# A change to a kernel

A Trainium2 kernel in Tile for eight cores. Each change is traced through the code before it is run; then its result is given, and at the end why.

## The inputs

From the reference program:

~~~python
kernel_name = 'mk_macaron_d1_jaxref_r8_86c20f'
~~~

The reference program's inputs, by name, type and shape, before any split over the cores:

~~~text
L0_attn_x: bfloat16 [4, 512, 512]
L0_attn_Wqkv: bfloat16 [512, 384]
L0_attn_bqkv: bfloat16 [384]
L0_attn_Wo: bfloat16 [128, 512]
L0_attn_bo: bfloat16 [512]
L0_ffn_router_w: bfloat16 [512, 16]
L0_ffn_router_b: bfloat16 [16]
L0_ffn_router_bias: bfloat16 [16]
L0_ffn_ew1: bfloat16 [16, 512, 128]
L0_ffn_eb1: bfloat16 [16, 128]
L0_ffn_ew2: bfloat16 [16, 512, 128]
L0_ffn_eb2: bfloat16 [16, 128]
L0_ffn_ew3: bfloat16 [16, 128, 512]
L0_ffn_eb3: bfloat16 [16, 512]
L0_ffn_sw1: bfloat16 [512, 256]
L0_ffn_sb1: bfloat16 [256]
L0_ffn_sw2: bfloat16 [512, 256]
L0_ffn_sb2: bfloat16 [256]
L0_ffn_sw3: bfloat16 [256, 512]
L0_ffn_sb3: bfloat16 [512]
~~~

## The kernel

This version passes the check below.

~~~python
import concourse.bass as bass
from concourse import mybir
from concourse.libnrt import ArmIdentity, get_dma_mask_from_physical, logical_to_physical_core_id
import ml_dtypes
import numpy as np
BF = mybir.dt.bfloat16
F32 = mybir.dt.float32
U32 = mybir.dt.uint32
ALU = mybir.AluOpType
ACT = mybir.ActivationFunctionType
AX = mybir.AxisListType
ET = mybir.EngineType
CORE = (ET.PE, ET.Activation, ET.DVE)
E = 16
D = 512
NBASE = 3
NEAR = 8
LEVELS = ((3,), (4,), (5,), (6,), (7,), (8, 9), (10, 11), (12, 13, 14, 15))
def input_shard_spec():
    return {"L0_attn_x": (("core_a", "core_b"), "hbm", None)}
def kernel(tc, ins, outs):
    nc = tc.nc
    out = outs[0]
    g = {k[3:]: v for k, v in ins.items()}
    with (
        tc.sbuf_pool(name="const", bufs=1) as cp,
        tc.sbuf_pool(name="work", bufs=2) as wp,
        tc.sbuf_pool(name="big", bufs=1) as bp,
        tc.psum_pool(name="ps", bufs=2) as pp,
        tc.manual_schedule(engines=set(CORE)),
    ):
        x0 = [bp.tile([128, D], BF, name=f"x0_{j}") for j in range(2)]
        xv = g["attn_x"][0, :, :].rearrange("(p j) d -> j p d", j=2)
        nc.sync.dma_start(out=x0[0][:], in_=xv[0])
        nc.scalar.dma_start(out=x0[1][:], in_=xv[1])
        rb = cp.tile([128, E], BF, name="rb")
        nc.scalar.dma_start(out=rb[:], in_=g["ffn_router_b"][:].partition_broadcast(128))
        rbias = cp.tile([128, E], BF, name="rbias")
        nc.scalar.dma_start(out=rbias[:], in_=g["ffn_router_bias"][:].partition_broadcast(128))
        cst = np.zeros((128, 273), dtype=np.float32)
        cst[:, :128] = np.eye(128)
        cst[:, 128:144] = np.arange(16)
        cst[:, 144] = np.arange(128)
        cst[:, 145:273] = 2 * np.eye(128)
        ident = cp.tile([128, 273], BF, name="ident")
        nc.scalar.dma_start(out=ident[:], in_=nc.inline_tensor(cst.astype(ml_dtypes.bfloat16), name="cst")[:, :])
        nc.scalar.preload_act_table_set("exp_and_others")
        rw = cp.tile([128, 4, E], BF, name="rw")
        nc.sync.dma_start(out=rw[:], in_=g["ffn_router_w"][:, :].rearrange("(p k) e -> p k e", k=4))
        sw1 = cp.tile([128, 4, 256], BF, name="sw1")
        sw2 = cp.tile([128, 4, 256], BF, name="sw2")
        sw3 = cp.tile([128, 2, D], BF, name="sw3")
        sb = cp.tile([128, 2, 2], BF, name="sb")
        eb12 = cp.tile([16, 2, 128], BF, name="eb12")
        nc.sync.dma_start(out=eb12[:, 0, :], in_=g["ffn_eb1"][:, :])
        nc.sync.dma_start(out=eb12[:, 1, :], in_=g["ffn_eb2"][:, :])
        nc.sync.dma_start(out=sw1[:], in_=g["ffn_sw1"][:, :].rearrange("(p k) i -> p k i", k=4))
        nc.sync.dma_start(out=sw2[:], in_=g["ffn_sw2"][:, :].rearrange("(p k) i -> p k i", k=4))
        mhalf = cp.tile([128, 2], F32, name="mhalf")
        nc.gpsimd.memset(mhalf[:], -0.5)
        b3 = cp.tile([17, D], BF, name="b3")
        rows = cp.tile([1, 384], BF, name="rows")
        wqkv = cp.tile([128, 4, 384], BF, name="wqkv")
        wo = cp.tile([128, D], BF, name="wo")
        bo = cp.tile([128, D], BF, name="bo")
        nc.gpsimd.dma_start(out=sb[:, 0, :], in_=g["ffn_sb1"][:].rearrange("(p k) -> p k", k=2))
        nc.gpsimd.dma_start(out=sb[:, 1, :], in_=g["ffn_sb2"][:].rearrange("(p k) -> p k", k=2))
        ones = cp.tile([128, 512], BF, name="ones")
        nc.vector.memset(ones[:], 1.0)
        gT = cp.tile([17, 256], BF, name="gT")
        nc.vector.memset(gT[:], 1.0)
        w1 = [cp.tile([128, 4, 128], BF, name=f"w1_{s}") for s in range(E)]
        w2 = [cp.tile([128, 4, 128], BF, name=f"w2_{s}") for s in range(E)]
        w3 = [cp.tile([128, D], BF, name=f"w3_{s}") for s in range(E)]
        w3l = [bp.tile([128, D], BF, name=f"w3l{i}") for i in range(2)]
        hT = {k: bp.tile([128, 256], BF, name="h%s%d" % k) for k in [("s", 0), ("s", 1)] + [("e", i) for i in range(NBASE)]}
        for i in range(NBASE, E):
            hT["e", i] = hT["e", NBASE - 1]
        iota = ident[:, 128:144]
        scale = 128 ** -0.5
        def warm(n):
            wt = pp.tile([128, 512], F32, name="wt", tag="hp", bufs=4)
            for _ in range(n):
                nc.tensor.matmul(wt[:], ones[:, 0:128], ones[:], start=True, stop=True)
        def stats(x, mv):
            st = wp.tile([128, 6], F32, name="st", tag="st")
            nc.vector.bn_stats(st[:], x[:])
            return lambda: nc.vector.bn_aggr(mv, st[:])
        def layernorm_T(xt, eps, stats_fill=None, fill=None, n_warm=0):
            mv = wp.tile([128, 2, 2], F32, name="mv", tag="mv")
            xT = wp.tile([128, 4, 256], BF, name="xT", tag="xT")
            aggr = [stats(xt[j], mv[:, j, :]) for j in range(2)]
            for a in aggr:
                a()
            rstd = wp.tile([128, 2], F32, name="rstd", tag="rstd")
            nmr = wp.tile([128, 1], F32, name="nmr", tag="nmr")
            ve = wp.tile([128, 2], F32, name="ve", tag="ve")
            nc.vector.tensor_scalar(ve[:], mv[:, :, 1], eps, None, ALU.add)
            pw = nc.gpsimd.tensor_tensor(rstd[:], ve[:], mhalf[:], ALU.pow)
            more = stats_fill(pw) if stats_fill else None
            nc.vector.scalar_tensor_tensor(nmr[:], mv[:, 0, 0:1], -1.0, rstd[:, 0:1], ALU.mult, ALU.mult)
            xn = [wp.tile([128, D], BF, name=f"xn{j}", tag=f"xn{j}") for j in range(2)]
            tp = [pp.tile([128, 4, 128], BF, name="tp", tag="misc", bufs=2) for j in range(2)]
            nc.vector.tensor_scalar(xn[1][:], xt[1][:], mv[:, 1, 0:1], rstd[:, 1:2], ALU.subtract, ALU.mult)
            nc.scalar.activation(xn[0][:], xt[0][:], ACT.Identity, bias=nmr[:], scale=rstd[:, 0:1])
            if more:
                more()
            if fill:
                fill()
            warm(n_warm)
            for j in (1, 0):
                xk = xn[j][:].rearrange("t (p k) -> t k p", k=4)
                for k in range(4):
                    nc.tensor.transpose(tp[j][:, k, :], xk[:, k, :], ident[:, 0:128])
            nc.vector.tensor_copy(xT[:, :, 128:256], tp[1][:])
            nc.scalar.copy(xT[:, :, 0:128], tp[0][:])
            return xT
        order = cp.tile([128, E], U32, name="order")
        sbf = cp.tile([128, 4], F32, name="sbf")
        def sort(pw):
            sl = cp.tile([128, E], F32, name="sl")
            key = cp.tile([128, E], F32, name="key")
            left = cp.tile([128, E], F32, name="left")
            bm = cp.tile([128, 1], F32, name="bm")
            nc.vector.tensor_reduce(bm[:], rb[:], AX.X, ALU.max)
            nc.vector.tensor_scalar(bm[:], bm[:], -0.5, 5.0, ALU.mult, ALU.add)
            nc.scalar.activation(key[:], rb[:], ACT.Tanh, bias=bm[:], scale=0.5)
            nc.vector.scalar_tensor_tensor(key[:], key[:], 0.5, rbias[:], ALU.mult, ALU.add)
            nc.vector.max(sl[:, 0:8], key[:])
            nc.vector.max_index(order[:, 0:8], sl[:, 0:8], key[:])
            def fetch(s0):
                reg = nc.values_load_multi_w_load_instructions(order[0:1, s0:s0 + 8], engines=[ET.SP], min_val=0, max_val=E - 1,
                                                               skip_runtime_bounds_check_because="indices into a row of 16")[1]
                for i in range(8):
                    e, s = reg[i], s0 + i
                    nc.sync.dma_start(out=w1[s][:], in_=g["ffn_ew1"][bass.ds(e, 1), :, :].rearrange("e (p k) i -> p (e k) i", k=4))
                    nc.sync.dma_start(out=w2[s][:], in_=g["ffn_ew2"][bass.ds(e, 1), :, :].rearrange("e (p k) i -> p (e k) i", k=4))
                    nc.sync.dma_start(out=w3[s][:], in_=g["ffn_ew3"][bass.ds(e, 1), :, :].rearrange("e p d -> p (e d)"))
                    if s == 0:
                        nc.sync.dma_start(out=sw3[:], in_=g["ffn_sw3"][:, :].rearrange("(p k) i -> p k i", k=2))
            fetch(0)
            with tc.issue_after(pw.ins):
                nc.gpsimd.dma_start(out=b3[0:16, :], in_=g["ffn_eb3"][:, :])
                nc.gpsimd.dma_start(out=b3[16:17, :], in_=g["ffn_sb3"][:].unsqueeze(0))
                nc.gpsimd.dma_start(out=wqkv[:], in_=g["attn_Wqkv"][:, :].rearrange("(p k) i -> p k i", k=4))
                nc.gpsimd.dma_start(out=rows[:], in_=g["attn_bqkv"][:].unsqueeze(0))
                nc.gpsimd.dma_start(out=wo[:], in_=g["attn_Wo"][:, :])
                nc.gpsimd.dma_start(out=bo[:], in_=g["attn_bo"][:].partition_broadcast(128))
                nc.gpsimd.tensor_scalar(sbf[:, 0:2], sb[:, 0, :], 0.5, None, ALU.mult)
                nc.gpsimd.tensor_copy(sbf[:, 2:4], sb[:, 1, :])
            def rest():
                nc.vector.match_replace(left[:], sl[:, 0:8], key[:], -3.0e38)
                nc.vector.max(sl[:, 8:16], left[:])
                nc.vector.max_index(order[:, 8:16], sl[:, 8:16], left[:])
                fetch(8)
            return rest
        oh = cp.tile([16, 16], BF, name="oh")
        ohh = cp.tile([16, 16], BF, name="ohh")
        beyond = cp.tile([16, 16], BF, name="beyond")
        b12 = cp.tile([128, 2, 16], F32, name="b12")
        b1h = cp.tile([128, 16], F32, name="b1h")
        def slot_tables():
            nc.vector.tensor_tensor(oh[:], order[0:16, :], ident[0:16, 144:145].to_broadcast([16, 16]), ALU.is_equal)
            rank = cp.tile([16, 17], F32, name="rank")
            nc.vector.tensor_tensor(rank[:, 0:16], oh[:], iota[0:16, :], ALU.mult)
            nc.vector.tensor_scalar(ohh[:], oh[:], 0.5, None, ALU.mult)
            nc.vector.tensor_reduce(rank[:, 16:17], rank[:, 0:16], AX.X, ALU.add)
            nc.vector.tensor_scalar(beyond[:], iota[0:16, :], rank[:, 16:17], None, ALU.is_le)
        def bias_tables():
            nc.scalar.copy(b12[:], bps[:])
            nc.scalar.mul(b1h[:], bps[:, 0, :], 0.5)
        def ffn(xT, phases, finish=None, resid=None, resid2=None, fill=None):
            yp = [pp.tile([128, D], F32, name=f"yp{j}", tag=f"yp{j}", bufs=1) for j in range(2)]
            width = 128 * len(phases[0])
            hs = {}
            def cols(ph):
                return slice(ph * width, (ph + 1) * width)
            def first_layer(ph, kind, i):
                hp = pp.tile([128, 2, width], F32, name="hp", tag="hp", bufs=4)
                for m in range(2):
                    for k in range(4):
                        if kind == "s":
                            w = (sw1, sw2)[m][:, k, :].rearrange("p (q s) -> p s q", s=2)[:, i, :]
                        else:
                            w = (w1, w2)[m][i][:, k, :]
                        nc.tensor.matmul(hp[:, m, :], w, xT[:, k, cols(ph)], start=(k == 0), stop=(k == 3))
                hs[kind, i] = (hT[kind, i], sw3[:, i, :] if kind == "s" else w3[i][:])
                return hp
            def tanh(hp, bh):
                th = wp.tile([128, width], F32, name="th", tag="th", bufs=4)
                nc.scalar.activation(th[:], hp[:, 0, :], ACT.Tanh, bias=bh, scale=0.5)
                return th
            def gate_rows(ph, i):
                gb = pp.tile([128, width], F32, name="gb", tag="misc", bufs=2)
                nc.tensor.matmul(gb[:], ohh[:, i:i + 1].to_broadcast([16, 128]), gT[0:16, cols(ph)], start=True, stop=True)
                gs = wp.tile([128, width], F32, name="gs", tag="gs")
                nc.scalar.copy(gs[:], gb[:])
                return gs
            def combine(ph, i, hp, th, gb, meanwhile=None):
                t1 = wp.tile([128, width], F32, name="t1", tag="t1")
                t2 = wp.tile([128, width], F32, name="t2", tag="t2")
                nc.vector.scalar_tensor_tensor(t1[:], hp[:, 0, :], b12[:, 0, i:i + 1], gb, ALU.add, ALU.mult)
                nc.vector.scalar_tensor_tensor(t2[:], hp[:, 1, :], b12[:, 1, i:i + 1], t1[:], ALU.add, ALU.mult)
                if meanwhile:
                    meanwhile()
                nc.vector.scalar_tensor_tensor(hT["e", i][:, cols(ph)], th[:], 1.0, t2[:], ALU.add, ALU.mult)
            def project(kind, i, j):
                h, w = hs[kind, i]
                nc.tensor.matmul(yp[j][:], h[:, j * 128:(j + 1) * 128], w, start=False, stop=False)
            def b3_gate(j):
                nc.tensor.matmul(yp[j][:], gT[:, j * 128:(j + 1) * 128], b3[:], start=not resid, stop=False)
            lp = [pp.tile([128, E], F32, name="lp", tag="misc", bufs=2) for j in range(2)]
            sc = wp.tile([128, 2, E], F32, name="sc", tag="sc")
            i8 = wp.tile([128, 2, 8], U32, name="i8", tag="i8")
            nmx, ex, sm, rs, m8 = ([wp.tile([128, w], F32, name=f"{n}{j}", tag=f"{n}{j}") for j in range(2)]
                                   for n, w in (("nmx", 1), ("ex", E), ("sm", 1), ("rs", 1), ("m8", 8)))
            for j in range(2):
                for k in range(4):
                    nc.tensor.matmul(lp[j][:], xT[:, k, j * 128:(j + 1) * 128], rw[:, k, :], start=(k == 0), stop=False)
                nc.tensor.matmul(lp[j][:], ones[0:1, 0:128], rb[0:1, :], start=False, stop=True)
            for j in range(2):
                nc.vector.tensor_reduce(nmx[j][:], lp[j][:], AX.X, ALU.max, negate=True)
            for j in range(2):
                nc.scalar.activation(ex[j][:], lp[j][:], ACT.Exp, bias=nmx[j][:], accum_out=sm[j][:])
            early = [first_layer(0, "s", 0), first_layer(0, "s", 1)]
            for j in range(2):
                nc.vector.reciprocal(rs[j][:], sm[j][:])
            for j in range(2):
                nc.vector.scalar_tensor_tensor(sc[:, j, :], ex[j][:], rs[j][:], rbias[:], ALU.mult, ALU.add)
            for j in range(2):
                nc.vector.max(m8[j][:], sc[:, j, :])
            for j in range(2):
                nc.vector.max_index(i8[:, j, :], m8[j][:], sc[:, j, :])
            eq = wp.tile([128, 2, 2, E], BF, name="eq", tag="eq")
            for j in range(2):
                nc.vector.tensor_tensor(eq[:, j, :, :], i8[:, j, 0:2].unsqueeze(2).to_broadcast([128, 2, E]),
                                        iota.unsqueeze(1).to_broadcast([128, 2, E]), ALU.is_equal)
            mk = wp.tile([128, 2, E], BF, name="mk", tag="mk")
            nc.vector.tensor_tensor(mk[:], eq[:, :, 0, :], eq[:, :, 1, :], ALU.add)
            gate = wp.tile([128, 2, E], BF, name="gate", tag="gate")
            nc.vector.tensor_tensor(gate[:], mk[:], sc[:], ALU.mult)
            if fill:
                fill()
            if resid:
                for j in range(2):
                    nc.tensor.matmul(yp[j][:], ident[:, 145:273], resid[j][:], start=True, stop=False)
            early.append(first_layer(0, "e", 0))
            if len(phases) == 2:
                early.append(first_layer(0, "e", 1))
            gp = pp.tile([16, 256], BF, name="gp", tag="misc", bufs=2)
            for j in range(2):
                nc.tensor.transpose(gp[:, j * 128:(j + 1) * 128], gate[:, j, :], ident[:, 0:128])
            ce = pp.tile([16, 2], F32, name="ce", tag="misc", bufs=2)
            for ph, js in enumerate(phases):
                for j in js:
                    nc.tensor.matmul(ce[:, ph:ph + 1], mk[:, j, :], ones[:, 0:1], start=(j == js[0]), stop=(j == js[-1]))
            cb = wp.tile([16, 2], BF, name="cb", tag="cb")
            ctl = wp.tile([1, 2, 8], U32, name="ctl", tag="ctl")
            n_ph = len(phases)
            two = n_ph == 2
            def shared_early(i):
                th = tanh(early[i], sbf[:, i:i + 1])
                hb = wp.tile([128, width], F32, name="hb", tag="hb")
                nc.scalar.activation(hb[:], early[i][:, 0, :], ACT.Identity, bias=sbf[:, i:i + 1], scale=0.5)
                return th, hb
            if two:
                for ph in range(2):
                    nc.scalar.copy(w3l[ph][:], w3[2][:])
            for ph, js in enumerate(phases):
                u = [shared_early(0), shared_early(1)]
                if ph == 0:
                    nc.scalar.copy(gT[0:16, :], gp[:])
                    th0 = tanh(early[2], b1h[:, 0:1])
                if resid2 and ph == 0:
                    nc.scalar.copy(resid2[0][0][:], resid2[1][0][:])
                for i in range(2):
                    t = wp.tile([128, width], F32, name="t2", tag="t2")
                    nc.vector.scalar_tensor_tensor(t[:], early[i][:, 1, :], sbf[:, 2 + i:3 + i], u[i][1][:], ALU.add, ALU.mult)
                    nc.vector.scalar_tensor_tensor(hT["s", i][:, cols(ph)], u[i][0][:], 1.0, t[:], ALU.add, ALU.mult)
                    if i == 0 and ph == 0:
                        nc.vector.tensor_copy(cb[:, 0:n_ph], ce[:, 0:n_ph])
                if two:
                    if ph == 1:
                        early += [first_layer(ph, "e", 0), first_layer(ph, "e", 1)]
                    gbt = pp.tile([128, 3, width], F32, name="gbt", tag="misc", bufs=2)
                    for i in range(3):
                        nc.tensor.matmul(gbt[:, i, :], ohh[:, i:i + 1].to_broadcast([16, 128]), gT[0:16, cols(ph)], start=True, stop=True)
                    gst = wp.tile([128, 3, width], F32, name="gst", tag="gst")
                    nc.scalar.copy(gst[:], gbt[:])
                    gbs = [gst[:, i, :] for i in range(3)]
                else:
                    early.append(first_layer(ph, "e", 1))
                    gbs = [gate_rows(ph, 0)[:]]
                if ph == 0:
                    cs = pp.tile([1, 2, 16], F32, name="cs", tag="misc", bufs=2)
                    for i in range(n_ph):
                        nc.tensor.matmul(cs[:, i, :], cb[:, i:i + 1], beyond[:], start=True, stop=True)
                    nc.vector.tensor_copy(ctl[:, 0:n_ph, 0:5], cs[:, 0:n_ph, 3:8])
                    nc.vector.tensor_copy(ctl[:, 0:n_ph, 5:8], cs[:, 0:n_ph, 8:14].rearrange("p h (a b) -> p h a b", b=2)[:, :, :, 0])
                if ph == 1:
                    th0 = tanh(early[2], b1h[:, 0:1])
                th1 = tanh(early[3], b1h[:, 1:2])
                hp2 = first_layer(ph, "e", 2)
                if not two:
                    gbs.append(gate_rows(ph, 1)[:])
                combine(ph, 0, early[2], th0, gbs[0])
                th2 = tanh(hp2, b1h[:, 2:3])
                if resid2 and ph == 0:
                    nc.scalar.copy(resid2[0][1][:], resid2[1][1][:])
                for j in js:
                    b3_gate(j)
                    project("s", 0, j)
                    project("s", 1, j)
                if not two:
                    gbs.append(gate_rows(ph, 2)[:])
                combine(ph, 1, early[3], th1, gbs[1])
                for j in js:
                    project("e", 0, j)
                combine(ph, 2, hp2, th2, gbs[2])
                if not two:
                    nc.scalar.copy(w3l[ph][:], w3[2][:])
                for j in js:
                    project("e", 1, j)
                cond = nc.values_load_multi_w_load_instructions(ctl[0:1, ph, :], engines=CORE, min_val=0, max_val=1024,
                                                                skip_runtime_bounds_check_because="token counts")[1]
                def late(i):
                    with tc.If(cond[i] > 0):
                        for s_ in LEVELS[i]:
                            gb = gate_rows(ph, s_)
                            hp = first_layer(ph, "e", s_)
                            th = tanh(hp, b1h[:, s_:s_ + 1])
                            combine(ph, s_, hp, th, gb[:], lambda: [project("e", s_ - 1, j) for j in js])
                        nc.scalar.copy(w3l[ph][:], w3[s_][:])
                        if i + 1 < len(LEVELS):
                            late(i + 1)
                late(0)
                if ph + 1 < n_ph:
                    early = [first_layer(ph + 1, *k) for k in (("s", 0), ("s", 1))]
                for j in js:
                    nc.tensor.matmul(yp[j][:], hT["e", NBASE - 1][:, j * 128:(j + 1) * 128], w3l[ph][:], start=False, stop=True)
                    if finish:
                        finish(j, yp[j])
            return yp
        x1 = [bp.tile([128, D], F32, name=f"x1_{j}") for j in range(2)]
        warm(18)
        xT = layernorm_T(x0, 1e-5, sort, slot_tables)
        bps = pp.tile([128, 2, 16], F32, name="bps", tag="hp", bufs=4)
        for i in range(2):
            nc.tensor.matmul(bps[:, i, :], eb12[:, i, :], oh[:], start=True, stop=True)
        y = ffn(xT, ((0, 1),), resid=x0, fill=bias_tables)
        qps = pp.tile([128, 2], F32, name="qps", tag="misc", bufs=2)
        for i in range(2):
            nc.tensor.matmul(qps[:, i:i + 1], rows[0:1, 128 * i:128 * (i + 1)], ones[0:1, 0:1], start=True, stop=True)
        qkb = cp.tile([128, 2], F32, name="qkb")
        def qk_bias(pw):
            nc.vector.tensor_scalar(qkb[:, 0:1], qps[:, 0:1], scale, None, ALU.mult)
            nc.vector.tensor_copy(qkb[:, 1:2], qps[:, 1:2])
        xT = layernorm_T(y, 4e-5, qk_bias, n_warm=7)
        x1b = bp.tile([128, 2, D], F32, name="x1b")
        qT = bp.tile([128, 256], BF, name="qT")
        kv = [bp.tile([128, 512], BF, name=f"kv{i}") for i in range(2)]
        hp = [pp.tile([128, 256], F32, name="hp", tag="hp", bufs=4) for i in range(2)]
        vp = pp.tile([128, 2, 128], F32, name="vp", tag="misc", bufs=2)
        def qk_mm(m):
            for k in range(4):
                nc.tensor.matmul(hp[m][:], wqkv[:, k, m * 128:(m + 1) * 128], xT[:, k, :], start=(k == 0), stop=(k == 3))
        qk_mm(1)
        for j in range(2):
            nc.tensor.matmul(vp[:, j, :], ones[0:1, 0:128], rows[0:1, 256:384], start=True, stop=False)
            for k in range(4):
                nc.tensor.matmul(vp[:, j, :], xT[:, k, j * 128:(j + 1) * 128], wqkv[:, k, 256:384], start=False, stop=(k == 3))
        qk_mm(0)
        nc.vector.tensor_scalar(kv[0][:, 0:256], hp[1][:], qkb[:, 1:2], None, ALU.add)
        nc.scalar.copy(kv[0][:, 256:512], vp[:].rearrange("p j d -> p (j d)"))
        nc.vector.tensor_scalar(qT[:], hp[0][:], scale, qkb[:, 0:1], ALU.mult, ALU.add)
        for j in range(2):
            nc.scalar.mul(x1[j][:], y[j][:], 0.5)
        pieces = ((0, 0, D), (1, 0, D // 2), (1, D // 2, D))
        gath = [bp.tile([128, 7, b - a], BF, name=f"gath{i}") for i, (j, a, b) in enumerate(pieces)]
        res = [bp.tile([128, b - a], BF, name=f"res{i}") for i, (j, a, b) in enumerate(pieces)]
        pid = nc.sync.partition_id()
        o = out[:, :, :].rearrange("b (h p j) d -> j (b h) p d", h=2, j=2)
        with tc.collective(replica_groups=[list(range(8))], shared_outs=[kv[1][:]] + [t[:] for t in gath], sems=4) as cc:
            recv = cc.sems[0]
            for arm in tc.SwitchCoreId([ET.Pool], n=128):
                me = arm.logical % 8
                peer = logical_to_physical_core_id(arm.logical - me + (me ^ 1), 0)
                mask = get_dma_mask_from_physical(arm.pa.phys, peer)
                cc.remote_dma(kv[1][:], kv[0][:], remote_sem=recv, pid=peer % 8, routing_id=arm.pa.rid, dma_engine_mask=mask)
                cc.wait_inc(recv, bin(mask).count("1"), acquire=[kv[1][:]])
            hi = [bp.tile([128, D], BF, name=f"hi{j}") for j in range(2)]
            lo = [bp.tile([128, D], BF, name=f"lo{j}") for j in range(2)]
            for j in range(2):
                nc.gpsimd.tensor_tensor(x1b[:, j, :], x1[j][:], bo[:], ALU.add)
                nc.scalar.copy(hi[j][:], x1b[:, j, :])
                nc.gpsimd.tensor_tensor(lo[j][:], x1b[:, j, :], hi[j][:], ALU.subtract)
            pT = bp.tile([128, 4, 256], BF, name="pT")
            rsum = wp.tile([128, 2], F32, name="rsum", tag="rsum")
            rinv = wp.tile([128, 2], F32, name="rinv", tag="rinv")
            pf = [wp.tile([128, 512], F32, name=f"pf{j}", tag=f"pf{j}", bufs=1) for j in range(2)]
            nm = wp.tile([128, 2, 3], F32, name="nm", tag="nm")
            sp = [pp.tile([128, 512], F32, name="sp", tag="hp", bufs=4) for j in range(2)]
            p = [wp.tile([128, 512], BF, name=f"p{j}", tag=f"p{j}") for j in range(2)]
            tp = [pp.tile([128, 4, 128], BF, name="tp", tag="misc", bufs=2) for j in range(2)]
            def scores(j, h):
                nc.tensor.matmul(sp[j][:, h * 256:(h + 1) * 256], qT[:, j * 128:(j + 1) * 128], kv[h][:, 0:256], start=True, stop=True)
            def row_max(j, h):
                nc.vector.tensor_reduce(nm[:, j, h:h + 1], sp[j][:, h * 256:(h + 1) * 256], AX.X, ALU.max, negate=True)
            for h in range(2):
                for j in range(2):
                    scores(j, h)
                if h == 0:
                    warm(3)
                for j in range(2):
                    row_max(j, h)
            for j in range(2):
                nc.vector.tensor_tensor(nm[:, j, 2:3], nm[:, j, 0:1], nm[:, j, 1:2], ALU.min)
                nc.scalar.activation(pf[j][:], sp[j][:], ACT.Exp, bias=nm[:, j, 2:3], accum_out=rsum[:, j:j + 1])
            for j in range(2):
                nc.vector.reciprocal(rinv[:, j:j + 1], rsum[:, j:j + 1])
                nc.vector.tensor_scalar(p[j][:], pf[j][:], rinv[:, j:j + 1], None, ALU.mult)
            ap = [pp.tile([128, D], F32, name=f"ap{j}", tag=f"yp{j}", bufs=1) for j in range(2)]
            for j in range(2):
                for k, t in enumerate((hi[j], lo[j])):
                    nc.tensor.matmul(ap[j][:], ident[:, 0:128], t[:], start=(k == 0), stop=False)
            warm(2)
            for j in range(2):
                for k in range(4):
                    nc.tensor.transpose(tp[j][:, k, :], p[j][:, k * 128:(k + 1) * 128], ident[:, 0:128])
                nc.vector.tensor_copy(pT[:, :, j * 128:(j + 1) * 128], tp[j][:])
            op = pp.tile([128, 256], F32, name="op", tag="misc", bufs=2)
            oT = bp.tile([128, 256], BF, name="oT")
            x2 = [bp.tile([128, D], F32, name=f"x2_{j}") for j in range(2)]
            for j in range(2):
                c = slice(j * 128, (j + 1) * 128)
                for k in range(4):
                    nc.tensor.matmul(op[:, c], kv[k // 2][:, 256 + (k % 2) * 128:256 + (k % 2 + 1) * 128], pT[:, k, c], start=(k == 0), stop=(k == 3))
                nc.scalar.copy(oT[:, c], op[:, c])
            for j in range(2):
                nc.tensor.matmul(ap[j][:], oT[:, j * 128:(j + 1) * 128], wo[:], start=False, stop=True)
            def finish2(j, yp):
                for i, (jj, a, b) in enumerate(pieces):
                    if jj == j:
                        nc.vector.scalar_tensor_tensor(res[i][:], yp[:, a:b], 0.5, x2[j][:, a:b], ALU.mult, ALU.add)
                for i, (jj, a, b) in enumerate(pieces):
                    if jj == j:
                        send(i, j, a, b)
            def send(i, j, a, b):
                for arm in tc.SwitchCoreId([ET.Pool], n=128):
                    me = arm.logical % 8
                    base = arm.logical - me
                    root = logical_to_physical_core_id(base, 0)
                    if me:
                        mask = get_dma_mask_from_physical(arm.pa.phys, root)
                        cc.remote_dma(gath[i][:, me - 1, :], res[i][:], remote_sem=cc.sems[1 + i], pid=root % 8, routing_id=arm.pa.rid, dma_engine_mask=mask)
                    else:
                        n = sum(bin(get_dma_mask_from_physical(logical_to_physical_core_id(base + r, 0), root)).count("1") for r in range(1, 8))
                        cc.wait_inc(cc.sems[1 + i], n, acquire=[gath[i][:]])
                nc.sync.dma_start(out=o[j, 0, :, a:b], in_=res[i][:], cond=(pid == 0))
                nc.sync.dma_start(out=o[j, 1:8, :, a:b].rearrange("r p f -> p r f"), in_=gath[i][:], cond=(pid == 0))
            xT = layernorm_T(ap, 1e-5, n_warm=10)
            ffn(xT, ((0,), (1,)), finish2, resid2=(x2, ap))
~~~

## The check

Each version is built for the chip and then run in the instruction-level simulator with its race detector on. The run must end, and the outputs must be finite and agree with the reference within bounds. A version can fail by a data race, a semaphore race, a deadlock, NaN or inf, wrong values, a read of memory that it has not written, or a refusal by the build. The simulator fills memory that was never written with NaN and refuses most reads of bytes that still belong to an earlier tile. Tile gives a tile its slot at its first write; tiles of one tag take their slots in the order in which the code first writes them, while other ready work may be reordered; a deadlock over slots is found when the kernel is built. The race detector takes semaphore waits and drains, with what follows from them, as order. Queue order serves between TensorE's matmuls and transposes, except in the row-tile case below; on another engine it does not order a compute instruction's write after an earlier compute instruction's read, whatever the distance. It also counts as data races, when nothing orders them, two engines on one PSUM bank and 32-partition quadrant, reads included; two matmuls from different row tiles of one tiling mode into one bank and quadrant; and two Pool instructions in which different Q7 cores both read or both write the same 16 partitions, the cores being counted from each operand's start partition. A wait on an engine's compute instruction covers its earlier compute instructions. Most reads of SBUF or PSUM bytes last written under another tensor's name are refused, padding included.

## Change 1, to the kernel above

~~~diff
--- before.py
+++ after.py
@@ -79,7 +79,7 @@
         iota = ident[:, 128:144]
         scale = 128 ** -0.5
         def warm(n):
-            wt = pp.tile([128, 512], F32, name="wt", tag="hp", bufs=4)
+            wt = pp.tile([128, 512], F32, name="wt", tag="hp", bufs=3)
             for _ in range(n):
                 nc.tensor.matmul(wt[:], ones[:, 0:128], ones[:], start=True, stop=True)
         def stats(x, mv):
@@ -175,8 +175,9 @@
             hs = {}
             def cols(ph):
                 return slice(ph * width, (ph + 1) * width)
-            def first_layer(ph, kind, i):
-                hp = pp.tile([128, 2, width], F32, name="hp", tag="hp", bufs=4)
+            def first_layer(ph, kind, i, hp=None):
+                if hp is None:
+                    hp = pp.tile([128, 2, width], F32, name="hp", tag="hp", bufs=3)
                 for m in range(2):
                     for k in range(4):
                         if kind == "s":
@@ -204,6 +205,14 @@
                 if meanwhile:
                     meanwhile()
                 nc.vector.scalar_tensor_tensor(hT["e", i][:, cols(ph)], th[:], 1.0, t2[:], ALU.add, ALU.mult)
+            def combine_all(ph, items):
+                ts = [[wp.tile([128, width], F32, name=f"c{a}{n}", tag=f"c{a}{n}", bufs=1) for a in range(2)] for n in range(len(items))]
+                for (i, hp, th, gs), (t1, t2) in zip(items, ts):
+                    nc.vector.scalar_tensor_tensor(t1[:], hp[:, 0, :], b12[:, 0, i:i + 1], gs, ALU.add, ALU.mult)
+                for (i, hp, th, gs), (t1, t2) in zip(items, ts):
+                    nc.vector.scalar_tensor_tensor(t2[:], hp[:, 1, :], b12[:, 1, i:i + 1], t1[:], ALU.add, ALU.mult)
+                for (i, hp, th, gs), (t1, t2) in zip(items, ts):
+                    nc.vector.scalar_tensor_tensor(hT["e", i][:, cols(ph)], th[:], 1.0, t2[:], ALU.add, ALU.mult)
             def project(kind, i, j):
                 h, w = hs[kind, i]
                 nc.tensor.matmul(yp[j][:], h[:, j * 128:(j + 1) * 128], w, start=False, stop=False)
@@ -222,7 +231,8 @@
                 nc.vector.tensor_reduce(nmx[j][:], lp[j][:], AX.X, ALU.max, negate=True)
             for j in range(2):
                 nc.scalar.activation(ex[j][:], lp[j][:], ACT.Exp, bias=nmx[j][:], accum_out=sm[j][:])
-            early = [first_layer(0, "s", 0), first_layer(0, "s", 1)]
+            pair = pp.tile([128, len(phases), 2, width], F32, name="pair", tag="pair", bufs=1)
+            early = [first_layer(0, "s", i, pair[:, i, :, :] if i < len(phases) else None) for i in range(2)]
             for j in range(2):
                 nc.vector.reciprocal(rs[j][:], sm[j][:])
             for j in range(2):
@@ -263,16 +273,11 @@
                 hb = wp.tile([128, width], F32, name="hb", tag="hb")
                 nc.scalar.activation(hb[:], early[i][:, 0, :], ACT.Identity, bias=sbf[:, i:i + 1], scale=0.5)
                 return th, hb
-            if two:
-                for ph in range(2):
-                    nc.scalar.copy(w3l[ph][:], w3[2][:])
             for ph, js in enumerate(phases):
                 u = [shared_early(0), shared_early(1)]
                 if ph == 0:
                     nc.scalar.copy(gT[0:16, :], gp[:])
                     th0 = tanh(early[2], b1h[:, 0:1])
-                if resid2 and ph == 0:
-                    nc.scalar.copy(resid2[0][0][:], resid2[1][0][:])
                 for i in range(2):
                     t = wp.tile([128, width], F32, name="t2", tag="t2")
                     nc.vector.scalar_tensor_tensor(t[:], early[i][:, 1, :], sbf[:, 2 + i:3 + i], u[i][1][:], ALU.add, ALU.mult)
@@ -288,6 +293,8 @@
                     gst = wp.tile([128, 3, width], F32, name="gst", tag="gst")
                     nc.scalar.copy(gst[:], gbt[:])
                     gbs = [gst[:, i, :] for i in range(3)]
+                    if resid2 and ph == 0:
+                        nc.scalar.copy(resid2[0][0][:], resid2[1][0][:])
                 else:
                     early.append(first_layer(ph, "e", 1))
                     gbs = [gate_rows(ph, 0)[:]]
@@ -303,7 +310,8 @@
                 hp2 = first_layer(ph, "e", 2)
                 if not two:
                     gbs.append(gate_rows(ph, 1)[:])
-                combine(ph, 0, early[2], th0, gbs[0])
+                if not two:
+                    combine(ph, 0, early[2], th0, gbs[0])
                 th2 = tanh(hp2, b1h[:, 2:3])
                 if resid2 and ph == 0:
                     nc.scalar.copy(resid2[0][1][:], resid2[1][1][:])
@@ -313,12 +321,19 @@
                     project("s", 1, j)
                 if not two:
                     gbs.append(gate_rows(ph, 2)[:])
-                combine(ph, 1, early[3], th1, gbs[1])
+                if two:
+                    combine_all(ph, [(0, early[2], th0, gbs[0]), (1, early[3], th1, gbs[1]), (2, hp2, th2, gbs[2])])
+                else:
+                    combine(ph, 1, early[3], th1, gbs[1])
                 for j in js:
                     project("e", 0, j)
-                combine(ph, 2, hp2, th2, gbs[2])
+                if not two:
+                    combine(ph, 2, hp2, th2, gbs[2])
                 if not two:
                     nc.scalar.copy(w3l[ph][:], w3[2][:])
+                if ph + 1 < n_ph:
+                    pair = pp.tile([128, 2, 2, width], F32, name="pair", tag="pair", bufs=1)
+                    early = [first_layer(ph + 1, "s", i, pair[:, i, :, :]) for i in range(2)]
                 for j in js:
                     project("e", 1, j)
                 cond = nc.values_load_multi_w_load_instructions(ctl[0:1, ph, :], engines=CORE, min_val=0, max_val=1024,
@@ -334,8 +349,6 @@
                         if i + 1 < len(LEVELS):
                             late(i + 1)
                 late(0)
-                if ph + 1 < n_ph:
-                    early = [first_layer(ph + 1, *k) for k in (("s", 0), ("s", 1))]
                 for j in js:
                     nc.tensor.matmul(yp[j][:], hT["e", NBASE - 1][:, j * 128:(j + 1) * 128], w3l[ph][:], start=False, stop=True)
                     if finish:
@@ -344,7 +357,7 @@
         x1 = [bp.tile([128, D], F32, name=f"x1_{j}") for j in range(2)]
         warm(18)
         xT = layernorm_T(x0, 1e-5, sort, slot_tables)
-        bps = pp.tile([128, 2, 16], F32, name="bps", tag="hp", bufs=4)
+        bps = pp.tile([128, 2, 16], F32, name="bps", tag="hp", bufs=3)
         for i in range(2):
             nc.tensor.matmul(bps[:, i, :], eb12[:, i, :], oh[:], start=True, stop=True)
         y = ffn(xT, ((0, 1),), resid=x0, fill=bias_tables)
@@ -359,7 +372,7 @@
         x1b = bp.tile([128, 2, D], F32, name="x1b")
         qT = bp.tile([128, 256], BF, name="qT")
         kv = [bp.tile([128, 512], BF, name=f"kv{i}") for i in range(2)]
-        hp = [pp.tile([128, 256], F32, name="hp", tag="hp", bufs=4) for i in range(2)]
+        hp = [pp.tile([128, 256], F32, name="hp", tag="hp", bufs=3) for i in range(2)]
         vp = pp.tile([128, 2, 128], F32, name="vp", tag="misc", bufs=2)
         def qk_mm(m):
             for k in range(4):
@@ -375,12 +388,12 @@
         nc.vector.tensor_scalar(qT[:], hp[0][:], scale, qkb[:, 0:1], ALU.mult, ALU.add)
         for j in range(2):
             nc.scalar.mul(x1[j][:], y[j][:], 0.5)
-        pieces = ((0, 0, D), (1, 0, D // 2), (1, D // 2, D))
+        pieces = ((0, 0, D), (1, 0, D))
         gath = [bp.tile([128, 7, b - a], BF, name=f"gath{i}") for i, (j, a, b) in enumerate(pieces)]
         res = [bp.tile([128, b - a], BF, name=f"res{i}") for i, (j, a, b) in enumerate(pieces)]
         pid = nc.sync.partition_id()
         o = out[:, :, :].rearrange("b (h p j) d -> j (b h) p d", h=2, j=2)
-        with tc.collective(replica_groups=[list(range(8))], shared_outs=[kv[1][:]] + [t[:] for t in gath], sems=4) as cc:
+        with tc.collective(replica_groups=[list(range(8))], shared_outs=[kv[1][:]] + [t[:] for t in gath], sems=3) as cc:
             recv = cc.sems[0]
             for arm in tc.SwitchCoreId([ET.Pool], n=128):
                 me = arm.logical % 8
@@ -399,7 +412,7 @@
             rinv = wp.tile([128, 2], F32, name="rinv", tag="rinv")
             pf = [wp.tile([128, 512], F32, name=f"pf{j}", tag=f"pf{j}", bufs=1) for j in range(2)]
             nm = wp.tile([128, 2, 3], F32, name="nm", tag="nm")
-            sp = [pp.tile([128, 512], F32, name="sp", tag="hp", bufs=4) for j in range(2)]
+            sp = [pp.tile([128, 512], F32, name="sp", tag="hp", bufs=3) for j in range(2)]
             p = [wp.tile([128, 512], BF, name=f"p{j}", tag=f"p{j}") for j in range(2)]
             tp = [pp.tile([128, 4, 128], BF, name="tp", tag="misc", bufs=2) for j in range(2)]
             def scores(j, h):
@@ -458,5 +471,7 @@
                         cc.wait_inc(cc.sems[1 + i], n, acquire=[gath[i][:]])
                 nc.sync.dma_start(out=o[j, 0, :, a:b], in_=res[i][:], cond=(pid == 0))
                 nc.sync.dma_start(out=o[j, 1:8, :, a:b].rearrange("r p f -> p r f"), in_=gath[i][:], cond=(pid == 0))
+            for i in range(2):
+                nc.scalar.copy(w3l[i][:], w3[2][:])
             xT = layernorm_T(ap, 1e-5, n_warm=10)
             ffn(xT, ((0,), (1,)), finish2, resid2=(x2, ap))
~~~

### Trace

1. Hunks in order.
 - `warm`: tag `hp` goes from 4 slots to 3; the same change is made at `bps`, attention `hp` and `sp`.
 - `first_layer`: optional `hp` argument, otherwise an `hp` tile with `bufs=3`.
 - `combine_all`: new; SBUF tiles `c00`..`c12`, one slot each, three DVE passes writing `hT["e",0..2]`.
 - `pair`: new PSUM tag with one slot, for the shared first layers.
 - Initial `w3l` copies leave `ffn` and go before the last `layernorm_T`.
 - `resid2[0][0]` copy moves after the `gst` copy.
 - Two-phase path: `combine` calls become one `combine_all`.
 - Next phase's shared layers move ahead of `project("e", 1, j)` and `late(0)`.
 - `pieces` goes from three to two; `sems` goes from 4 to 3.

2. PSUM budget. Tags: `hp` 3, `misc` 2, `yp0` 1, `yp1` 1, `pair` 1, which is 8 banks. `pair` in the first `ffn` is `[128, 1, 2, 256]` F32 = 2048 bytes; in the second, `[128, 2, 2, 128]` F32 = 2048 bytes. Each is exactly one bank, and the Trainium skill's PSUM page gives 8 banks of 2 KiB per partition. The space fits with nothing spare.

3. Does `hp` deadlock with three slots in the first `ffn`? First writes on TensorE run: warm, `bps`, s1, e0, e1, hp2 (s0 sits in `pair`).
 - With warm finished, `bps`, s1 and e0 can hold all three slots.
 - e1 needs `bps` released. Its readers are `nc.scalar.copy(b12[:], bps[:])` and `nc.scalar.mul(b1h[:], ...)`, run through `fill()`. On ScalarE they follow only the Exp, which needs `lp`, written earlier on TensorE.
 - hp2 needs another slot, for instance that of s1: its readers are `shared_early(1)` and the DVE operation with `early[i][:, 1, :]`. DVE reaches it after the `cb` copy, which needs `ce`, issued before e1. ScalarE reaches it before `gate_rows(ph, 0)`. Nothing there depends on hp2.
 - The first late `hp` takes e0's slot, released by `combine(ph, 0, ...)`.
 No cycle appears.

4. The same question in the two-phase `ffn`. Phase 0 writes e0, e1, hp2: exactly three tiles.
 - `combine_all` reads all three and needs `th2`, which needs hp2. Is hp2 blocked by something `combine_all` frees? No: e0 and e1 occupy two slots, the third was released by the last `warm` or `sp`, so hp2 gets it.
 - The late `hp` for s=3 waits for a slot freed by the second pass of `combine_all`, traced before the `If`. Levels such as (8, 9) and (12..15) free each tile in their own `combine`.
 - Phase 1 repeats: `early += [first_layer(ph, "e", 0), ...]`, then hp2, again three.
 Closed by the count.

5. `misc` order in that `ffn`: lp0, lp1, gp, ce, gbt, cs over two slots. gbt needs gp released (`nc.scalar.copy(gT[0:16, :], gp[:])`, earlier on ScalarE); cs needs ce released (`cb` copy). Both precede their waiters and are unaffected by the change.

6. `th` has four slots, and phase 0 creates five: u0, u1, th0, th1, th2. th2 takes u0's slot, released by the DVE write of `hT["s", 0]`, which precedes `combine_all` in DVE order and needs nothing from th2. In phase 1, u0 takes u1's old slot and u1 takes th0's if no late level ran; the third pass of `combine_all` frees th0. Late levels free theirs in `combine`. `hb` and `t2` rotate through two slots with readers in the same short loop.

7. `pair` and bank sharing. In the two-phase `ffn`, shared layers 0 and 1 now lie in one bank. Can `start=True` of layer 1 spoil layer 0? Each group of four matmuls closes before the next begins, and the PSUM page says that the start clears written-bits and leaves data. So finished sums survive.
 - Can ScalarE read layer 1 while DVE reads layer 0 in that bank? Both `shared_early` calls are traced before the DVE reads, and the accesses are to one tile, so Tile's same-bank tracking for one tensor orders DVE after ScalarE. That costs time only.
 - TensorE writes both halves before either reader is traced, so the same tracking orders the reads after the writes.

8. Phase 1's `pair` takes its single slot before `late(0)`. The earlier tile's readers are the `shared_early(0/1)` and `early[i][:, 1, :]` operations, all traced above. TensorE waiting there is not waited on by them: their inputs are the earlier matmuls and ScalarE results. The new tile then stays live across the `If` blocks, which never touch tag `pair`, so no slot is wanted inside them.

9. Name rebinding: `early` is replaced while `early[2]` and `early[3]` might still be wanted. `combine_all(ph, [(0, early[2], ...), (1, early[3], ...)])` comes first, and `th0`, `th1` are made before it. Phase 1 appends e0 and e1 at indices 2 and 3 again. `shared_early` reads the enclosing `early`, so it sees the new list. `hs` entries are rewritten with identical values because `hT` and `sw3` do not depend on the phase.

10. `combine_all` operands: hp slice in PSUM, `b12` column scalar, `gs` from `gst` in SBUF; only one PSUM tensor input, so the PSUM page's limit holds. Tags are distinct for a in 0..1, n in 0..2. Six tiles of 512 bytes add 3 KiB, a small growth. In phase 1 each `c` tile's slot is released by the later pass of phase 0 on DVE, with a Tile wait. Values equal the old formula: (h0+b)·g, then (h1+b)·t1, then (th+1)·t2.
 - Does writing `hT["e", 2]` earlier harm? Late levels share that buffer, but they come afterwards: `combine`'s `meanwhile` projects slot s−1 before overwriting. The first late level projects e2 from `hT["e", 2]`, already written.

11. `w3l` move. `for i in range(2): nc.scalar.copy(w3l[i][:], w3[2][:])` runs before the final `ffn`. Earlier users of `w3l[0]` are the first `ffn`'s copies and its closing matmul, all traced before; Tile orders the overwrite. Phase 0's late levels touch only `w3l[0]`, so `w3l[1]` still holds `w3[2]` at phase 1. `w3[2]` was fetched in `fetch(0)`. No late level means `w3l` pairs with `hT["e", 2]`, as required.

12. `resid2[0][0]` copy. `yp0` shares its single slot with `ap0`, so `b3_gate(0)` waits for this copy. ScalarE performs it after `gst`, whose `gbt` matmuls precede `b3_gate(0)` on TensorE. The copy of `ap1` follows th2 (from hp2, also earlier on TensorE), and `yp1` is first written in phase 1. `x2[0]` is complete before `finish2(0, ...)` by its data dependence. No loop forms.

13. Attention slots: warm, hp1, hp0, sp0, sp1, wt, wt. hp1 and hp0 are read on DVE into `kv[0]` and `qT`, which the scores need anyway. `warm(3)` uses the slot outside sp0 and sp1; `warm(2)` can reuse that slot once its own matmuls are done, or one freed by the Exp, which depends only on scores. Closed.

14. Collective. `pieces` gives indices 0 and 1, so `cc.sems[1 + i]` reaches 2 and `sems=3` supplies 0..2. `shared_outs` is `kv[1]`, `gath0`, `gath1`. `gath` totals 7168 × 2 = 14336 bytes, as before (7168 + 2 × 3584). Piece 1 is now [128, 512], the shape piece 0 already uses, and the wait count is computed from the masks rather than the size. Each semaphore serves one piece once. `o[j, ..., 0:D]` covers each j once.

15. Operand form: `pair[:, i, :, :]` is a three-dimensional access pattern indexed as `hp[:, m, :]`, just as `xk[:, k, :]` is. Each output starts at partition 0 and stays in one bank.

16. Weighing: no fault was found. The riskiest new access is phase 1's write of the one-slot `pair` ahead of `late(0)`, closed by the earlier readers `shared_early` and the DVE operations on `early[i][:, 1, :]`. The three-slot `hp` count is the next risk, closed in steps 3 and 4. Forecast: the version should pass.

Verdict before the run: it passes the check (chance of passing: 88 in 100).

### Result

The version passed the check.

## Why change 1 passed

A near version deadlocked:

~~~text
concourse.bass_interp.DeadlockException: Deadlock detected!
Tile hp_1513 (needed by I-1508, BassTileConditionalBlock from kernel.py::341) is waiting for a slot of tag 'hp' (without tag= or offset=, a tile's tag is its name) of pool 'ps' (bufs=4); only 1 of that tag's slots is held (by pair_1471), but this control-flow block can't start until as many are free as its body uses.
If the tiles on a line above must be live at the same time, raise bufs= for their tag or give some of them another tag.
Core 0, ins I-1797, InstMatmult from kernel.py::352 deadlocked waiting for instruction I-1709, InstTensorScalarPtr from kernel.py::207 to complete in instruction I-1797
[cut]
~~~

From that version to this one (the hunks that bear on the fault; 4 others are left out):

~~~diff
--- before.py
+++ after.py
@@ -178,5 +178,5 @@
             def first_layer(ph, kind, i, hp=None):
                 if hp is None:
-                    hp = pp.tile([128, 2, width], F32, name="hp", tag="hp", bufs=4)
+                    hp = pp.tile([128, 2, width], F32, name="hp", tag="hp", bufs=3)
                 for m in range(2):
                     for k in range(4):
@@ -232,5 +232,6 @@
             for j in range(2):
                 nc.scalar.activation(ex[j][:], lp[j][:], ACT.Exp, bias=nmx[j][:], accum_out=sm[j][:])
-            early = [first_layer(0, "s", 0), first_layer(0, "s", 1)]
+            pair = pp.tile([128, len(phases), 2, width], F32, name="pair", tag="pair", bufs=1)
+            early = [first_layer(0, "s", i, pair[:, i, :, :] if i < len(phases) else None) for i in range(2)]
             for j in range(2):
                 nc.vector.reciprocal(rs[j][:], sm[j][:])
@@ -332,5 +333,5 @@
                     nc.scalar.copy(w3l[ph][:], w3[2][:])
                 if ph + 1 < n_ph:
-                    pair = pp.tile([128, 2, 2, width], F32, name="pair", tag="hp", bufs=4)
+                    pair = pp.tile([128, 2, 2, width], F32, name="pair", tag="pair", bufs=1)
                     early = [first_layer(ph + 1, "s", i, pair[:, i, :, :]) for i in range(2)]
                 for j in js:
~~~

The place most likely to break is the second `ffn`, where phase 1's shared layers are now computed before `late(0)`. Their result stays live until `shared_early` in the next phase, so it holds a PSUM slot across the `tc.If` block.

The near version gave that tile `tag="hp", bufs=4`. Its message says one `hp` slot was held by `pair_1471`, and that the block "can't start until as many are free as its body uses". Three of four were free and that was not enough, so the body counts for all four: it creates one `hp` tile per late level entry, 13 in all. The readers of `pair` come after the block, so the wait never ends.

The rule comes from the message. The line that satisfies it is `name="pair", tag="pair", bufs=1`: the held tile is outside `hp`, and `first_layer` with `bufs=3` leaves 3 + 1 + 2 + 2 = 8 banks. At each block start the live `hp` tiles are e0, e1 and hp2, whose readers, in `combine_all` or `combine` and `tanh`, are all traced before `late(0)`, so all three slots can come free. In the kernel before the change, the shared layers were issued after `late(0)`, which protected it.

On a chip. No chip run of this version is shown, and a pass in the simulator leaves that open.

The trace in hindsight. Step 8 decided it: `pair` stays live across "the `If` blocks, which never touch tag `pair`". Step 4 is false in "waits for a slot freed by the second pass": by the message the whole block waits until as many slots are free as its body uses, likely all three here. Step 3 has the same gap with "The first late `hp` takes e0's slot, released by `combine(ph, 0, ...)`": hp2's release in `combine(ph, 2, ...)` likely counts too. Neither alters the outcome, since those reads precede `late(0)`. Step 6 is wrong in "if no late level ran": slots are assigned when the kernel is built, so the late levels' `th` tiles count whichever branch runs; the earlier `th` readers also precede `late(0)`, so this does no harm. The totals recount: 8 banks, 3 KiB of `c` tiles, 14336 bytes of `gath`. The pass settles the doubts about slot cycles in steps 3 to 6 and 13 for the build.

To carry over. When work is moved ahead of a `tc.If` block, count the slots of each tag held across the block by tiles that its body does not use: by the message the block can't start until as many slots are free as its body uses, so such a tile that lives past it needs another tag, or a slot beyond those that the body uses.
